# Conditioned attention layers, tanh recurrence and capacity-limited routed expert MLPs

A Trainium2 kernel in raw Bass, and a series of changes to it. Each change is traced through the code, then its result is given.

The kernel runs two attention passes over pairs of batches, then a recurrence of two time steps per turn with router logits and a dense MLP whose result is first written to `out`. In `experts`, the Pool queue scatters token rows into `xtab_d`, and the sync queue loads each expert's rows into `xe[u]` and its weights into `ew1[u]` and `ew2[u]`, with `u` the parity of the expert; the weights of experts 0 and 1 are loaded earlier, in `recurrence`. The tensor queue transposes the rows and multiplies high and low F32R parts, the scalar, vector and Pool queues make those parts, the scalar and vector queues make the hidden layer, and the vector queue adds the bias and the gathered `base[u]` rows. The Pool queue gathers `base[u]` by token and scatters `ye[u]` to `out`. Semaphores with cumulative counts order the hand-overs between queues within a stage, and DMA streams that need telling apart have a semaphore per parity or per chunk.

## The inputs

The reference program's inputs, by name, type and shape:

~~~text
x: float32 [64, 64, 256]
cond_1024: float32 [64, 256]
L0_cond_WQ_w: float32 [256, 1024]
L0_cond_WQ_b: float32 [1024]
L0_cond_WK_w: float32 [256, 1024]
L0_cond_WK_b: float32 [1024]
L0_cond_WV_w: float32 [256, 1024]
L0_cond_WV_b: float32 [1024]
L0_cond_WO_w: float32 [1024, 256]
L0_cond_WO_b: float32 [256]
L0_ffn_g_info: float32 [12, 2, 256]
L0_ffn_W_qkv: float32 [256, 768]
L0_ffn_W_proj: float32 [256, 256]
L0_ffn_b_proj: float32 [256]
L1_cond_Wx: float32 [256, 256]
L1_cond_Wh: float32 [256, 256]
L1_cond_b: float32 [256]
L1_ffn_router_w: float32 [256, 8]
L1_ffn_router_b: float32 [8]
L1_ffn_w1: float32 [8, 256, 1024]
L1_ffn_b1: float32 [8, 1024]
L1_ffn_w2: float32 [8, 1024, 256]
L1_ffn_b2: float32 [8, 256]
L1_ffn_ow1: float32 [256, 1024]
L1_ffn_ob1: float32 [1024]
L1_ffn_ow2: float32 [1024, 256]
L1_ffn_ob2: float32 [256]
~~~

## The kernel

This version passes the check below. Parts that the changes do not touch are left out, as marked.

~~~python
from contextlib import ExitStack
import numpy as np
import concourse.bass as bass
from concourse import mybir
ALU = mybir.AluOpType
ACT = mybir.ActivationFunctionType
F32 = mybir.dt.float32
F32R = mybir.dt.float32r
BF16 = mybir.dt.bfloat16
U32 = mybir.dt.uint32
X = mybir.AxisListType.X
P = 128
B, L, D = 64, 64, 256
KT = D // P
PAIRS = B // 2
H0, HD0 = 16, 64
HT = H0 * HD0 // P
H1, HD1 = 16, 16
REG = 5
W0 = L + 2
SPB = 4
NSLOT = H1 + 2
E, CAP, HID = 8, 320, 1024
FT = HID // P
STEPS2 = L // 2
XROWS = E * CAP
NEG = -1.0e30
CAPT = [(0, 128), (128, 128), (256, 64)]
def shape_constants():
# ... lines 30 to 48 left out
    tok_row = np.tile((np.arange(L) >= REG).astype(np.float32)[None], (P, 1))
# ... lines 50 to 54 left out
    e_minus = np.tile(np.arange(E, dtype=np.float32)[None] - E, (P, 1))
# ... lines 56 to 66 left out
def bc(ap, shape):
    return ap.unsqueeze(len(ap.shape)).broadcast_to(shape)
def build(nc, t, CONST_AT):
    with ExitStack() as outer:
        def sbuf(ctx, name, shape, dt=F32):
            return ctx.enter_context(nc.sbuf_tensor(name, shape, dt))
        def sem(ctx, name):
            return ctx.enter_context(nc.semaphore(name))
# ... lines 75 to 80 left out
        avw_d = nc.dram_tensor("avw_d", [B * H0, D], F32).ap()
        x1_d = nc.dram_tensor("x1_d", [B, L, D], F32).ap()
        xtab_d = nc.dram_tensor("xtab_d", [XROWS + B * L, D + 1], F32).ap()
# ... lines 84 to 113 left out
def star_pass(nc, c, sbuf, sem, t, const, ident, ident_h, consts, qgblk, fq, fk, fv, sims, avw_d, xtab_d):
# ... lines 115 to 131 left out
    with ExitStack() as s:
# ... lines 133 to 139 left out
        pst = s.enter_context(nc.psum_tensor("pst", [P, 2, 512], F32))
        psa = s.enter_context(nc.psum_tensor("psa", [P, 2, 512], F32))
        psv = s.enter_context(nc.psum_tensor("psv", [B, 4, 512], F32))
# ... lines 143 to 164 left out
        def _(sp):
            for done, pieces in loads:
                for dst, src in pieces:
                    with nc.allow_non_contiguous_dma(reason="bias columns"):
                        sp.dma_start(dst, src).then_inc(done, 16)
            sp.wait_ge(unused_set, 1)
            parts = XROWS // P // 4
            for n in range(parts):
                sp.dma_start(xtab_d[n * 4 * P:(n + 1) * 4 * P].rearrange("(p r) d -> p (r d)", p=P),
                             unused[:].rearrange("p r d -> p (r d)")).then_inc(filled, 16)
            sp.wait_ge(avw_done, H0 // 2)
            sp.dma_start(avw_d.rearrange("(b h) d -> b h d", h=H0), avw_rows).then_inc(avw_stored, 16)
            sp.wait_ge(filled, 16 * parts)
        @block.tensor
        def _(pe):
            pe.wait_ge(key_loaded, 64)
            for k in range(KT):
                m = pe.transpose(pst[:, 0, k * B:(k + 1) * B], cond[:, k * P:(k + 1) * P], ident[0:B, 0:B])
            m.then_inc(condT_ps, 1)
            pe.wait_ge(condT_done, 1)
            for w, out, ready in ((wk, psa[:, 0], ak_ps), (wv, psa[:, 1], av_ps)):
                if w is wv:
                    pe.wait_ge(wv_loaded, 48)
                for n in range(HT):
                    for k in range(KT):
                        m = pe.matmul(out[:, n * B:(n + 1) * B], w[:, k, n * P:(n + 1) * P], condT[:, k],
                                      start=(k == 0), stop=(k == KT - 1))
                m.then_inc(ready, 1)
            pe.wait_ge(g2_done, 1)
            pe.matmul(pst[:, 1, 0:KT], const("same_head"), g2[:], start=True, stop=True).then_inc(gs_ps, 1)
            pe.wait_ge(av_done, 1)
            pe.wait_ge(wo_loaded, 16)
            for n in range(H0 // 2):
                if n >= 2:
                    pe.wait_ge(avw_done, n - 1)
                for a in range(2):
                    m = pe.matmul(psv[:, 2 * (n % 2) + a, 0:D], avT[64 * a:64 * a + 64, n],
                                  wo[64 * a:64 * a + 64, n], start=True, stop=True)
                m.then_inc(avw_ps, 1)
        @block.vector
        def _(dve):
            dve.memset(unused[:], 0.0).then_inc(unused_zero, 1)
            dve.memset(kblk[:], 0.0)
            dve.memset(acond[:], 0.0).then_inc(pad_set, 1)
            dve.wait_ge(key_loaded, 64)
            dve.wait_ge(unused_zero, 1)
            dve.tensor_copy(unused[:, :, D].bitcast(U32), const("free_id")).then_inc(unused_set, 1)
            dve.tensor_copy(ident_h[:], ident)
            for n in range(SPB // 2):
                dve.tensor_copy(band_h[:, n], const("band"))
            dve.wait_ge(condT_ps, 1)
            dve.tensor_copy(condT[:].rearrange("p k b -> p (k b)"), pst[:, 0, 0:KT * B]).then_inc(condT_done, 1)
            dve.wait_ge(ak_ps, 1)
            dve.tensor_tensor(akT[:], psa[:, 0].rearrange("p (m b) -> p m b", b=B), bc(bk[:], [P, HT, B]),
                              ALU.add).then_inc(ak_done, 1)
            dve.wait_ge(wv_loaded, 48)
            dve.tensor_tensor(g2[:], g[:], g[:], ALU.mult).then_inc(g2_done, 1)
            dve.wait_ge(av_ps, 1)
            dve.tensor_tensor(avT[:], psa[:, 1].rearrange("p (m b) -> p m b", b=B), bc(bv[:], [P, HT, B]),
                              ALU.add).then_inc(av_done, 1)
            dve.wait_ge(gs_root, 1)
            dve.reciprocal(g2[:], gn[:]).then_inc(gs_inv, 1)
            dve.wait_ge(gs_inv, 1)
            dve.tensor_tensor(gn[:], g2[:], g[:], ALU.mult).then_inc(gn_done, 1)
            dve.wait_ge(gn_done, 1)
            dve.tensor_tensor(qgblk[:], headones, bc(gn[:], [P, KT, H1]), ALU.mult)
            for n in range(H0 // 2):
                dve.wait_ge(avw_ps, n + 1)
                dve.tensor_copy(avw_rows[:, 2 * n:2 * n + 2], psv[:, 2 * (n % 2):2 * (n % 2) + 2, 0:D]).then_inc(avw_done, 1)
        @block.scalar
        def _(act):
            act.wait_ge(gs_ps, 1)
            act.activation(gn[:], pst[:, 1, 0:KT], ACT.Sqrt).then_inc(gs_root, 1)
    with ExitStack() as s:
# ... lines 239 to 247 left out
        score = s.enter_context(nc.psum_tensor("score", [P, 4, 512], F32))
        bank = [s.enter_context(nc.psum_tensor(f"bank{n}", [P, 512], F32)) for n in range(4)]
# ... lines 250 to 252 left out
        S = {n: sem(s, "a_" + n) for n in names.split()}
# ... lines 254 to 262 left out
        def _(sp):
            def load(i, first=False):
                if not first:
                    sp.wait_ge(S["xT_ps"], i)
                sp.dma_start(xrow[:], t["x"][bass.ds(i * 2, 2)].rearrange("b l d -> (b l) d")).then_inc(S["x_loaded"], 16)
                if first:
                    sp.wait_ge(avw_stored, 16)
                else:
                    sp.wait_ge(S["y_ps"], i)
                sp.dma_start(avw[:], avw_d[bass.ds(i * 2 * H0, 2 * H0)]).then_inc(S["avw_loaded"], 16)
            load(0, True)
            with sp.Fori(1, PAIRS) as i:
                load(i)
        Q_BANK, K_BANK = (1, 3), (2, 0)
        W_BANK, A_BANK, ATT_BANK, Y_BANK = (1, 3), 2, (1, 3), 0
        V_BANK, F_BANK, FV_BANK, X_BANK, SIM_BANK = (2, 1, 3, 2), 0, 1, 3, 2
# ... lines 279 to 527 left out
        def _(pool):
            def condition_keys(i, first=False):
                if not first:
                    pool.wait_ge(S["v_ps"], i * 4)
                for a in range(2):
                    m = pool.tensor_tensor(kblk[:, :, :, a * (2 * L + 1)], akT[:, :, bass.ds(i * 2, 2)],
                                           bc(upper_lower[a].broadcast_to([P, HT]), [P, HT, 2]), ALU.mult)
                m.then_inc(S["ak_set"], 1)
            def normalise(i):
                for half in range(2):
                    pool.wait_ge(S["inv_done"], i * 2 + half + 1)
                    pool.wait_ge(S["pT_ps"], i * 2)
                    for a in range(2):
                        heads = slice(8 * half + a, 8 * half + 8, 2)
                        m = pool.tensor_tensor(pkey[:, heads], prob[:, heads, 1 - a:1 - a + L], bc(sm[:, heads], [P, 4, L]), ALU.mult)
                    m.then_inc(S["prob_done"], 1)
                pool.wait_ge(S["aT_ps"], i)
                for a in range(2):
                    m = pool.tensor_tensor(aw[:, a::2], prob[:, a::2, a * L], sm[:, a::2], ALU.mult)
                m.then_inc(S["aw_done"], 1)
                pool.wait_ge(S["aw_done"], i + 1)
                for q in range(2):
                    m = pool.tensor_tensor(acond[:, q * H0:(q + 1) * H0], aw[:], upper_lower[q].broadcast_to([P, H0]), ALU.mult)
                m.then_inc(S["acond_done"], 1)
            def keep_q(i):
                pool.wait_ge(S["fq_done"], i + 1)
                pool.tensor_copy(fq[:, :, bass.ds(i * P, P)], qs[:]).then_inc(S["fq_kept"], 1)
            condition_keys(0, True)
            normalise(0)
            with pool.Fori(0, PAIRS - 1) as i:
                condition_keys(i + 1)
                normalise(i + 1)
                keep_q(i)
            keep_q(PAIRS - 1)
def classes(nc, c, sbuf, sem, const, ident, sims, key_bias, reg_bias):
# ... lines 563 to 573 left out
    ps = c.enter_context(nc.psum_tensor("cls_ps", [P, 4, 512], F32))
    ps_reg = c.enter_context(nc.psum_tensor("cls_reg", [P, 2, 512], F32))
    ps_s = c.enter_context(nc.psum_tensor("cls_s", [P, 512], F32))
# ... lines 577 to 581 left out
    def _(act):
        act.activation(root[:], sims[:, :, H1:2 * H1], ACT.Sqrt).then_inc(rooted, 1)
    @block.tensor
    def _(pe):
        pe.wait_ge(ext_done, 1)
        pe.transpose(ps_s[0:2, 0:P], ext[:], ident).then_inc(extT_ps, 1)
        pe.wait_ge(end_set, 1)
        pe.matmul(ps_s[:, P:P + 2], ones2[:], endrow[:], start=True, stop=True).then_inc(end_ps, 1)
        pe.wait_ge(diag_done, 1)
        for n in range(4):
            m = pe.matmul(ps[:, n], seq_h[:], diag[:, 8 * n:8 * n + 8].rearrange("p a b -> p (a b)"), start=True, stop=True)
        m.then_inc(key_ps, 1)
        for n in range(8):
            if n >= 1:
                pe.wait_ge(reg_done, n)
            for q in range(2):
                m = pe.matmul(ps_reg[:, q, 0:4 * L], first_h[:, q],
                              diag[:, 4 * n:4 * n + 4].rearrange("p a b -> p (a b)"), start=True, stop=True)
            m.then_inc(reg_ps, 1)
    @block.vector
    def _(dve):
# ... lines 603 to 622 left out
        dve.tensor_reduce(ext[:, 0:1], low[:], X, ALU.max)
        dve.tensor_reduce(ext[:, 1:2], high[:], X, ALU.max).then_inc(ext_done, 1)
        dve.wait_ge(extT_ps, 1)
        then(dve.tensor_reduce(ends[:], ps_s[0:2, 0:P], X, ALU.max))
# ... lines 627 to 649 left out
def masked_pass(nc, c, sbuf, sem, t, const, ident, ident_h, fq, fk, fv, key_bias, reg_bias, x1T, x1_d):
# ... lines 651 to 668 left out
    score = c.enter_context(nc.psum_tensor("mscore", [P, 3, 512], F32))
    pt = [c.enter_context(nc.psum_tensor(f"mpt{n}", [P, 512], F32)) for n in range(2)]
    pr = c.enter_context(nc.psum_tensor("mpr", [P, 512], F32))
    po = c.enter_context(nc.psum_tensor("mpo", [P, 512], F32))
    px = c.enter_context(nc.psum_tensor("mpx", [P, 512], F32))
# ... lines 674 to 676 left out
    S = {n: sem(c, "m_" + n) for n in names.split()}
# ... lines 678 to 681 left out
    def _(sp):
        sp.dma_start(wp[:], t["L0_ffn_W_proj"].rearrange("(k p) n -> p k n", p=P)).then_inc(S["w_loaded"], 16)
        sp.dma_start(bp[:], t["L0_ffn_b_proj"].partition_broadcast(P)).then_inc(S["w_loaded"], 16)
        def step(i):
            sp.wait_ge(S["xb_done"], i)
            sp.dma_start(xrow[:], t["x"][bass.ds(i * 2, 2)].rearrange("b l d -> (b l) d")).then_inc(S["x_loaded"], 16)
            sp.wait_ge(S["x1_done"], i + 1)
            sp.dma_start(x1_d[bass.ds(i * 2, 2)].rearrange("b l d -> (b l) d"), x1[:]).then_inc(S["stored"], 16)
        step(0)
        with sp.Fori(1, PAIRS) as i:
            step(i)
        sp.wait_ge(S["stored"], 16 * PAIRS)
    def half_blocks(eng, i, k):
        for s in range(2):
# ... lines 696 to 699 left out
    def _(pool):
        def stage(i):
            pool.wait_ge(S["s_ps"], i)
            for k in range(KT):
                for s in range(2):
                    m = pool.tensor_tensor(rq[:, k, s, 0:8 * REG].rearrange("p (h r) -> p h r", r=REG), bc(head8, [P, 8, REG]),
                                           fq[:, k, bass.ds(i * P + s * L, REG)].unsqueeze(1).broadcast_to([P, 8, REG]), ALU.mult)
            m.then_inc(S["rq_set"], 1)
            half_blocks(pool, i, 1)
        def normalise(i):
            pool.wait_ge(S["inv_done"], i + 1)
            pool.wait_ge(S["pT_ps"], i * 3)
            pool.tensor_tensor(pkey[:], prob[:], bc(sm[:], [P, NSLOT, L]), ALU.mult).then_inc(S["prob_done"], 1)
        def residual(i):
            pool.wait_ge(S["x_loaded"], i * 16 + 16)
            pool.wait_ge(S["x1_done"], i)
            pool.tensor_tensor(xb[:], xrow[:], bp[:], ALU.add).then_inc(S["xb_done"], 1)
        pool.memset(rq[:], 0.0).then_inc(S["pads"], 1)
        pool.memset(vblk[:], 0.0).then_inc(S["pads"], 1)
        pool.wait_ge(S["pads"], 2)
        pool.wait_ge(S["w_loaded"], 32)
        stage(0)
        stage(1)
        normalise(0)
        def step(i, last=False):
            if not last:
                stage(i + 2)
            residual(i)
            normalise(i + 1)
        step(0)
        step(1)
        with pool.Fori(2, PAIRS - 2) as i:
            step(i)
        step(PAIRS - 2, True)
        residual(PAIRS - 1)
    @block.tensor
    def _(pe):
# ... lines 737 to 792 left out
        scores(1)
        def step(i, first=False, last=False):
            transposed(i)
            if not first:
# ... lines 797 to 809 left out
    def _(dve):
# ... lines 811 to 813 left out
        def softmax_max(i):
            dve.wait_ge(S["s_ps"], i + 1)
            dve.tensor_reduce(mx[:], sflat, X, ALU.max).then_inc(S["max_done"], 1)
        def softmax_sub(i):
            dve.wait_ge(S["max_done"], i + 1)
# ... lines 819 to 825 left out
        def registers(i):
# ... lines 827 to 839 left out
            dve.wait_ge(S["radd_done"], i + 1)
            dve.tensor_scalar(o, reg[:], 0.5, None, ALU.mult).then_inc(S["reg_done"], 1)
        def residual(i):
            dve.wait_ge(S["x_ps"], i + 1)
            dve.wait_ge(S["xb_done"], i + 1)
            dve.wait_ge(S["x1T_ps"], i)
            dve.wait_ge(S["stored"], i * 16)
            dve.tensor_tensor(x1[:], px[:, 0:D], xb[:], ALU.add).then_inc(S["x1_done"], 1)
        blocks(0)
# ... lines 849 to 851 left out
        softmax_sum(0)
        def step(i, first=False, last=False):
            softmax_max(i + 1)
            if not first:
# ... lines 856 to 870 left out
    def _(act):
# ... lines 872 to 874 left out
        def queries(i):
            act.wait_ge(S["s_ps"], i)
            act.copy(kp[:], fk[:, :, bass.ds(i * P, P)]).then_inc(S["k_set"], 1)
            act.copy(q[:], fq[:, :, bass.ds(i * P, P)]).then_inc(S["q_set"], 1)
        def stage_v(i):
            act.wait_ge(S["r_ps"], i)
            act.copy(v[:], fv[:, bass.ds(i, 1)].rearrange("p a b -> p (a b)")).then_inc(S["v_set"], 1)
        def values(i):
            act.wait_ge(S["v_set"], i + 1)
# ... lines 884 to 909 left out
        exps(0)
        def step(i, first=False, last=False):
            if not last:
                queries(i + 2)
# ... lines 914 to 929 left out
def recurrence(nc, c, sbuf, sem, t, const, ident, x1T, h_rows, logits, x1_d, x1_rows, ew1, ew2, eb1, e_loaded):
# ... lines 931 to 933 left out
    rw = sbuf(c, "rw", [P, KT, E])
    rbias, ob2 = sbuf(c, "rbias", [P, E]), sbuf(c, "ob2", [P, D])
    cond = sbuf(c, "rcond", [B, D])
    h = [sbuf(c, f"h{u}", [P, KT, 2 * B]) for u in range(2)]
    hid = sbuf(c, "ohid", [P, FT, P])
    hid_hi, hid_lo = sbuf(c, "ohid_hi", [P, FT, P], F32R), sbuf(c, "ohid_lo", [P, FT, P], F32R)
    ow2_hi, ow2_lo = sbuf(c, "ow2_hi", [P, FT, D], F32R), sbuf(c, "ow2_lo", [P, FT, D], F32R)
    y = sbuf(c, "oy", [P, D])
    ph = [[c.enter_context(nc.psum_tensor(f"ph{u}{m}", [P, 512], F32)) for m in range(KT)] for u in range(2)]
    pm = [c.enter_context(nc.psum_tensor(f"pm{n}", [P, 512], F32)) for n in range(2)]
    py = c.enter_context(nc.psum_tensor("py", [P, 512], F32))
    pr = c.enter_context(nc.psum_tensor("prow", [P, 512], F32))
    names = ("loaded rest_loaded base_done condT_ps h0_done h_ps h_done hid_ps hid_done hi_done lo_done ow2_hi_done ow2_lo_done y_ps y_done stored row_ps row_done logit_done")
    S = {n: sem(c, "r_" + n) for n in names.split()}
    x1_loaded = [sem(c, f"r_x1_loaded{n}") for n in range(4)]
    block = c.enter_context(nc.Block())
    def by_parity(ap, par, j, n):
        return ap.rearrange("b (j r) d -> b j r d", r=2)[:, bass.ds(j, n), par]
    CHUNK = STEPS2 // 4
    @block.sync
    def _(sp):
        loads = [
            (cond[:], t["cond_1024"]), (wx[:], t["L1_cond_Wx"].rearrange("(k p) n -> p k n", p=P)),
            (wh[:], t["L1_cond_Wh"].rearrange("(k p) n -> p k n", p=P)),
            (b[:], t["L1_cond_b"].rearrange("(m p) -> p m", p=P)),
        ]
        rest = [
            (ob1[:], t["L1_ffn_ob1"].rearrange("(m p) -> p m", p=P)),
            (rw[:], t["L1_ffn_router_w"].rearrange("(k p) n -> p k n", p=P)),
            (rbias[:], t["L1_ffn_router_b"].partition_broadcast(P)), (ob2[:], t["L1_ffn_ob2"].partition_broadcast(P)),
            (ow1[:], t["L1_ffn_ow1"].rearrange("(k p) n -> p k n", p=P)),
            (ow2[:], t["L1_ffn_ow2"].rearrange("(k p) n -> p k n", p=P)),
        ]
        for what, done in ((loads, "loaded"), (rest, "rest_loaded")):
            for dst, src in what:
                with nc.allow_non_contiguous_dma(reason="bias columns"):
                    sp.dma_start(dst, src).then_inc(S[done], 16)
        for n in range(4):
            for par in range(2):
                sp.dma_start(x1_rows[64 * par:64 * par + 64, n * CHUNK:(n + 1) * CHUNK],
                             by_parity(x1_d, par, n * CHUNK, CHUNK)).then_inc(x1_loaded[n], 16)
        for e in range(2):
            load_expert(nc, sp, t, e, ew1[e], ew2[e], eb1[e], e_loaded[e])
        with sp.Fori(0, STEPS2) as j:
            sp.wait_ge(S["y_done"], j + 1)
            for par in range(2):
                sp.dma_start(by_parity(t["out"], par, j, 1).rearrange("b j d -> b (j d)"),
                             y[64 * par:64 * par + 64]).then_inc(S["stored"], 16)
        sp.wait_ge(S["stored"], 32 * STEPS2)
    @block.gpsimd
    def _(pool):
        pool.wait_ge(S["rest_loaded"], 96)
        for n in range(4):
            pool.wait_ge(x1_loaded[n], 32)
            with pool.Fori(n * CHUNK, (n + 1) * CHUNK) as j:
                row = x1_rows[:, bass.ds(j, 1)].rearrange("p a d -> p (a d)")
                pool.tensor_tensor(row, row, ob2[:], ALU.add).then_inc(S["base_done"], 1)
    @block.tensor
    def _(pe):
        def inputs(j, u):
            for m in range(KT):
                for k in range(KT):
                    pe.matmul(ph[u][m][:, 0:P], wx[:, k, m * P:(m + 1) * P],
                              x1T[:, k, bass.ds(j * 2, 2)].rearrange("p t b -> p (t b)"),
                              start=(k == 0), stop=(k == KT - 1), skip_group_check=True)
        def step(j, u, par, first=False):
            src, o = (h[1 - u], B) if par == 0 else (h[u], 0)
            if first:
                pe.wait_ge(S["h0_done"], 1)
            else:
                pe.wait_ge(S["h_done"], j * 4 + 2 * par)
            for k in range(KT):
                for m in range(KT):
                    ins = pe.matmul(ph[u][m][:, par * B:(par + 1) * B], wh[:, k, m * P:(m + 1) * P], src[:, k, o:o + B],
                                    start=False, stop=True, skip_group_check=True)
                    if k == KT - 1:
                        ins.then_inc(S["h_ps"], 1)
        def mlp_up(j, u):
            pe.wait_ge(S["h_done"], j * 4 + 4)
            pe.wait_ge(S["hid_done"], j * 8)
            for half in range(2):
                for n in range(4):
                    for k in range(KT):
                        f = 4 * half + n
                        m = pe.matmul(pm[half][:, n * P:(n + 1) * P], ow1[:, k, f * P:(f + 1) * P], h[u][:, k],
                                      start=(k == 0), stop=(k == KT - 1))
                m.then_inc(S["hid_ps"], 1)
        def rows_and_logits(j, u):
            pe.wait_ge(S["row_done"], j)
            pe.wait_ge(S["logit_done"], j)
            for k in range(KT):
                m = pe.transpose(pr[:, k * P:(k + 1) * P], h[u][:, k], ident)
            for k in range(KT):
                m = pe.matmul(pr[:, D:D + E], h[u][:, k], rw[:, k], start=(k == 0), stop=(k == KT - 1))
            m.then_inc(S["row_ps"], 1)
        def mlp_down(j):
            pe.wait_ge(S["y_done"], j)
            pe.wait_ge(S["hi_done"], j + 1)
            pe.wait_ge(S["lo_done"], j + 1)
            for f in range(FT):
                pe.matmul(py[:, 0:D], hid_lo[:, f], ow2_hi[:, f], start=(f == 0), stop=False)
                pe.matmul(py[:, 0:D], hid_hi[:, f], ow2_lo[:, f], start=False, stop=False)
                m = pe.matmul(py[:, 0:D], hid_hi[:, f], ow2_hi[:, f], start=False, stop=(f == FT - 1))
            m.then_inc(S["y_ps"], 1)
        pe.wait_ge(S["loaded"], 64)
        for k in range(KT):
            m = pe.transpose(py[:, k * B:(k + 1) * B], cond[:, k * P:(k + 1) * P], ident[0:B, 0:B])
        m.then_inc(S["condT_ps"], 1)
        inputs(0, 0)
        step(0, 0, 0, True)
        step(0, 0, 1)
        def pair(j, u, first=False):
# ... lines 1046 to 1050 left out
            if not first:
                mlp_down(j - 2)
        pe.wait_ge(S["rest_loaded"], 96)
        pair(1, 1, True)
        pe.wait_ge(S["ow2_lo_done"], 1)
        with pe.Fori(1, STEPS2 // 2) as n:
            for u in range(2):
# ... lines 1058 to 1063 left out
    def _(act):
        act.wait_ge(S["loaded"], 64)
        act.wait_ge(S["condT_ps"], 1)
        act.copy(h[1][:, :, B:], py[:, 0:KT * B].rearrange("p (k b) -> p k b", b=B)).then_inc(S["h0_done"], 1)
        def split(j):
            act.wait_ge(S["hid_done"], j * 8 + 8)
            act.wait_ge(S["y_ps"], j)
            act.copy(hid_hi[:], hid[:]).then_inc(S["hi_done"], 1)
        def tanh(n, u):
            for par in range(2):
                for m in range(KT):
                    act.wait_ge(S["h_ps"], n * 8 + (4 * u + 2 * par + m + 1))
                    act.activation(h[u][:, m, par * B:(par + 1) * B], ph[u][m][:, par * B:(par + 1) * B], ACT.Tanh,
                                   bias=b[:, m:m + 1]).then_inc(S["h_done"], 1)
        tanh(0, 0)
        tanh(0, 1)
        act.wait_ge(S["rest_loaded"], 96)
        act.copy(ow2_hi[:], ow2[:]).then_inc(S["ow2_hi_done"], 1)
        split(0)
        with act.Fori(1, STEPS2 // 2) as n:
            for u in range(2):
                tanh(n, u)
                split(n * 2 + u - 1)
        split(STEPS2 - 1)
    @block.vector
    def _(dve):
        def two_steps(j):
            dve.wait_ge(S["lo_done"], j)
            for half in range(2):
                dve.wait_ge(S["hid_ps"], j * 2 + half + 1)
                for n in range(4):
                    f = 4 * half + n
                    dve.tensor_scalar(hid[:, f], pm[half][:, n * P:(n + 1) * P], ob1[:, f:f + 1], 0.0,
                                      ALU.add, ALU.max).then_inc(S["hid_done"], 1)
            dve.wait_ge(S["row_ps"], j + 1)
            dve.tensor_copy(h_rows[:, bass.ds(j, 1), 0:D].rearrange("p a d -> p (a d)"), pr[:, 0:D]).then_inc(S["row_done"], 1)
            dve.tensor_tensor(logits[:, bass.ds(j, 1)].rearrange("p a e -> p (a e)"), pr[:, D:D + E], rbias[:],
                              ALU.add).then_inc(S["logit_done"], 1)
        def low(j):
            dve.wait_ge(S["y_ps"], j)
            dve.wait_ge(S["hi_done"], j + 1)
            dve.tensor_tensor(hid_lo[:], hid[:], hid_hi[:].bitcast(F32), ALU.subtract).then_inc(S["lo_done"], 1)
        def out(j):
            dve.wait_ge(S["y_ps"], j + 1)
            dve.wait_ge(S["stored"], j * 32)
            dve.wait_ge(S["base_done"], j + 1)
            dve.tensor_tensor(y[:], py[:, 0:D], x1_rows[:, bass.ds(j, 1)].rearrange("p a d -> p (a d)"),
                              ALU.add).then_inc(S["y_done"], 1)
        dve.tensor_copy(h_rows[:, :, D].bitcast(U32), const("tok"))
        dve.wait_ge(S["rest_loaded"], 96)
        two_steps(0)
        dve.wait_ge(S["ow2_hi_done"], 1)
        dve.tensor_tensor(ow2_lo[:], ow2[:], ow2_hi[:].bitcast(F32), ALU.subtract).then_inc(S["ow2_lo_done"], 1)
        low(0)
        with dve.Fori(1, STEPS2) as j:
            two_steps(j)
            out(j - 1)
            low(j)
        out(STEPS2 - 1)
def load_expert(nc, eng, t, e, w1, w2, b1, loaded):
    eng.dma_start(w1, t["L1_ffn_w1"][bass.ds(e, 1)].rearrange("a (k p) n -> p (a k) n", p=P)).then_inc(loaded, 16)
    eng.dma_start(w2, t["L1_ffn_w2"][bass.ds(e, 1)].rearrange("a (k p) n -> p (a k) n", p=P)).then_inc(loaded, 16)
    with nc.allow_non_contiguous_dma(reason="bias columns"):
        eng.dma_start(b1[:], t["L1_ffn_b1"][bass.ds(e, 1)].rearrange("a (m p) -> p (a m)", p=P)).then_inc(loaded, 16)
def experts(nc, c, sbuf, sem, t, const, ident, h_rows, logits, x1_d, xtab_d, fv, x1T, ew1, ew2, eb1,
            e_loaded):
    big = [P, STEPS2, E]
    eq, cand, hot, count, rank = (sbuf(c, n, big) for n in ("eq", "cand", "hot", "count", "rank"))
    top, eid, pos, ok, slot, gap = (sbuf(c, n, [P, STEPS2]) for n in ("top", "eid", "pos", "ok", "slot", "gap"))
    ones = sbuf(c, "ones", [P, STEPS2])
    idx, ids = sbuf(c, "idx", [P, STEPS2], U32), sbuf(c, "ids", [P, E, 3], U32)
    def cut(room, at, shape):
        n = int(np.prod(shape))
        names = " ".join("abcd"[:len(shape)])
        return room[:, at:at + n].rearrange(f"p ({names}) -> p {names}", **dict(zip("abcd", shape)))
    v_room, x_room = fv[:].rearrange("p j d -> p (j d)"), x1T[:].rearrange("p k t b -> p (k t b)")
    b2 = cut(v_room, 0, (E, D))
    ye = [cut(v_room, (E + 3 * u) * D, (3, D)) for u in range(2)]
    hT = cut(v_room, (E + 6) * D, (FT, CAP))
    xe = [cut(x_room, 3 * u * (D + 1), (3, D + 1)) for u in range(2)]
    base = [cut(x_room, 6 * (D + 1) + 3 * u * D, (3, D)) for u in range(2)]
    w1_hi, w1_lo = (sbuf(c, n, [P, KT, HID], F32R) for n in ("ew1_hi", "ew1_lo"))
    w2_hi, w2_lo = (sbuf(c, n, [P, FT, D], F32R) for n in ("ew2_hi", "ew2_lo"))
    xT_hi, xT_lo = sbuf(c, "xeT_hi", [P, KT, CAP], F32R), sbuf(c, "xeT_lo", [P, KT, CAP], F32R)
    hT_hi, hT_lo = sbuf(c, "ehT_hi", [P, FT, CAP], F32R), sbuf(c, "ehT_lo", [P, FT, CAP], F32R)
    pxT = c.enter_context(nc.psum_tensor("pxT", [P, KT, 512], F32))
    phid = [c.enter_context(nc.psum_tensor(f"phid{n}", [P, 512], F32)) for n in range(4)]
    pyo = [c.enter_context(nc.psum_tensor(f"pyo{n}", [P, 512], F32)) for n in range(2)]
    names = ("b2_loaded hot_done rank_ps idx_done base_zero ids_kept scattered xT_ps xT_hi xT_lo hid_ps hid_act hid_dve "
             "hid_hi hid_lo w1_hi w1_lo w2_hi w2_lo y_ps b2_done y_done")
    S = {n: sem(c, "e_" + n) for n in names.split()}
    step = sem(c, "e_step")
    x_loaded = [sem(c, f"e_x_loaded{u}") for u in range(2)]
    base_loaded = [sem(c, f"e_base_loaded{u}") for u in range(2)]
    y_stored = [sem(c, f"e_y_stored{u}") for u in range(2)]
    block = c.enter_context(nc.Block())
    x1_table, out_table = (a.rearrange("b l d -> (b l) d") for a in (x1_d, t["out"]))
    @block.sync
    def _(sp):
        sp.dma_start(b2.rearrange("p e d -> p (e d)"),
                     t["L1_ffn_b2"].rearrange("e d -> (e d)").partition_broadcast(P)).then_inc(S["b2_loaded"], 16)
        sp.wait_ge(S["scattered"], 16 * STEPS2)
        def load_rows(e, u):
            sp.dma_start(xe[u][:, 0:2], xtab_d[bass.ds(e * CAP, 2 * P)].rearrange("(n p) d -> p n d", p=P)).then_inc(x_loaded[u], 16)
            sp.dma_start(xe[u][0:64, 2], xtab_d[bass.ds(e * CAP + 2 * P, 64)]).then_inc(x_loaded[u], 16)
        for u in range(2):
            load_rows(u, u)
        with sp.Fori(0, E // 2 - 1) as n:
            for u in range(2):
                e = n * 2 + u
                sp.wait_ge(S["w1_lo"], e + 1)
                sp.wait_ge(S["w2_lo"], e + 1)
                sp.wait_ge(S["hid_act"], e * 4 + 4)
                sp.wait_ge(S["hid_dve"], e * 4 + 4)
                load_expert(nc, sp, t, e + 2, ew1[u], ew2[u], eb1[u], e_loaded[u])
                sp.wait_ge(S["xT_ps"], e + 1)
                sp.wait_ge(S["ids_kept"], e * 2 + 2)
                load_rows(e + 2, u)
    @block.gpsimd
    def _(pool):
        last_token = pool.to_reg(B * L - 1)
        def low_second(e, u):
            pool.wait_ge(S["w2_hi"], e + 1)
            pool.tensor_tensor(w2_lo[:], ew2[u], w2_hi[:].bitcast(F32), ALU.subtract).then_inc(S["w2_lo"], 1)
        def token(e, i, w):
            return bass.IndirectOffsetOnAxis(ids[0:w, e, i:i + 1], 0)
        def residual(e):
            u = e % 2
            pool.wait_ge(S["ids_kept"], e * 2 + 2)
            pool.wait_ge(S["y_done"], max(e - 1, 0) * 3)
            for i, (o, w) in enumerate(CAPT):
                pool.indirect_dma_start(base[u][0:w, i], None, x1_table, token(e, i, w), bounds_check=last_token,
                                        oob_is_err=False).then_inc(base_loaded[u], 16)
        def rows_out(e):
            u = e % 2
            for i, (o, w) in enumerate(CAPT):
                pool.wait_ge(S["y_done"], 3 * e + i + 1)
                pool.indirect_dma_start(out_table, token(e, i, w), ye[u][0:w, i], None, bounds_check=last_token,
                                        oob_is_err=False).then_inc(y_stored[u], 16)
        for u in range(2):
            pool.memset(base[u], 0.0).then_inc(S["base_zero"], 1)
        low_second(0, 0)
        pool.wait_ge(S["idx_done"], 1)
        for j in range(STEPS2):
            pool.indirect_dma_start(xtab_d, bass.IndirectOffsetOnAxis(idx[:, j:j + 1], 0), h_rows[:, j], None).then_inc(S["scattered"], 16)
        pool.wait_ge(S["base_zero"], 2)
        residual(0)
        residual(1)
        for e in range(1, E):
            low_second(e, e % 2)
            rows_out(e - 1)
            if e + 1 < E:
                residual(e + 1)
        rows_out(E - 1)
        for u in range(2):
            pool.wait_ge(y_stored[u], 48 * (E // 2))
    @block.tensor
    def _(pe):
        pe.wait_ge(S["hot_done"], 1)
        flat = "p j e -> p (j e)"
        pe.matmul(pxT[:, 0, 0:STEPS2 * E], const("same_b"), count[:].rearrange(flat), start=True, stop=False)
        pe.matmul(pxT[:, 0, 0:STEPS2 * E], const("drop"), hot[:].rearrange(flat), start=False, stop=False)
        pe.matmul(pxT[:, 0, 0:STEPS2 * E], const("before"),
                  count[:, STEPS2 - 1].unsqueeze(1).broadcast_to(big), start=False, stop=True).then_inc(S["rank_ps"], 1)
        pe.wait_ge(S["idx_done"], 1)
        def turn(e, n, u):
            pe.wait_ge(x_loaded[u], n * 32 + 32)
            pe.wait_ge(S["xT_lo"], e)
            for k in range(KT):
                for i, (o, w) in enumerate(CAPT):
                    m = pe.transpose(pxT[:, k, o:o + w], xe[u][0:w, i, k * P:(k + 1) * P], ident[0:w, 0:w])
            m.then_inc(S["xT_ps"], 1)
        def up(e, n, u):
            for part in ("xT_hi", "xT_lo", "w1_hi", "w1_lo"):
                pe.wait_ge(S[part], e + 1)
            for f in range(FT):
                pe.wait_ge(S["hid_act"] if f % 2 == 0 else S["hid_dve"], e * 4 + max(f // 2 - 1, 0))
                for k in range(KT):
                    hi, lo = w1_hi[:, k, f * P:(f + 1) * P], w1_lo[:, k, f * P:(f + 1) * P]
                    pe.matmul(phid[f % 4][:, 0:CAP], lo, xT_hi[:, k], start=(k == 0), stop=False)
                    pe.matmul(phid[f % 4][:, 0:CAP], hi, xT_lo[:, k], start=False, stop=False)
                    m = pe.matmul(phid[f % 4][:, 0:CAP], hi, xT_hi[:, k], start=False, stop=(k == KT - 1))
                m.then_inc(S["hid_ps"], 1)
        def down(e, u):
            pe.wait_ge(S["w2_hi"], e + 1)
            pe.wait_ge(S["w2_lo"], e + 1)
            for i, (o, w) in enumerate(CAPT):
                pe.wait_ge(S["b2_done"], e * 3 + max(i - 1, 0))
                out = pyo[0 if i != 1 else 1][0:w, 0:D]
                for f in range(FT):
# ... lines 1254 to 1259 left out
                    m = pe.matmul(out, hi, w2_hi[:, f], start=False, stop=(f == FT - 1))
                m.then_inc(S["y_ps"], 1)
        turn(0, 0, 0)
        def two(n):
# ... lines 1264 to 1276 left out
    def _(act):
        def high_first(e, u, n):
            act.wait_ge(e_loaded[u], n * 48 + 48)
            act.wait_ge(S["hid_ps"], e * FT)
            act.copy(w1_hi[:], ew1[u]).then_inc(S["w1_hi"], 1)
        def high_rows(e):
            act.wait_ge(S["xT_ps"], e + 1)
            act.copy(xT_hi[:], pxT[:, :, 0:CAP]).then_inc(S["xT_hi"], 1)
        def high_second(e, u):
            act.wait_ge(S["y_ps"], e * 3)
            act.copy(w2_hi[:], ew2[u]).then_inc(S["w2_hi"], 1)
        def hidden(e, u):
            for f in range(FT):
                if f % 2 == 0:
                    act.wait_ge(S["hid_ps"], e * FT + (f + 1))
                    act.activation(hT[:, f], phid[f % 4][:, 0:CAP], ACT.Relu, bias=eb1[u][:, f:f + 1]).then_inc(S["hid_act"], 1)
                    act.wait_ge(S["hid_act"], e * 4 + (f // 2 + 1))
                else:
                    act.wait_ge(S["hid_dve"], e * 4 + (f // 2 + 1))
                act.copy(hT_hi[:, f], hT[:, f]).then_inc(S["hid_hi"], 1)
        def one(n, u, last=False):
            e = n * 2 + u
            hidden(e, u)
            if not last:
                high_first(e + 1, 1 - u, n + u)
                high_rows(e + 1)
                high_second(e + 1, 1 - u)
        high_first(0, 0, 0)
        high_second(0, 0)
        high_rows(0)
        with act.Fori(0, E // 2 - 1) as n:
            one(n, 0)
            one(n, 1)
        one(E // 2 - 1, 0)
        one(E // 2 - 1, 1, True)
    @block.vector
    def _(dve):
# ... lines 1314 to 1326 left out
        for n in range(E):
            m = dve.tensor_tensor_scan(count[:, :, n], ones[:], hot[:, :, n], 0.0, ALU.mult, ALU.add)
        m.then_inc(S["hot_done"], 1)
        dve.wait_ge(S["rank_ps"], 1)
        then(dve.tensor_tensor(rank[:], hot[:], pxT[:, 0, 0:STEPS2 * E].rearrange("p (j e) -> p j e", e=E), ALU.mult))
        then(dve.tensor_reduce(pos[:], rank[:], X, ALU.add))
        then(dve.tensor_scalar(ok[:], pos[:], float(CAP), None, ALU.is_lt))
        then(dve.tensor_scalar(slot[:], eid[:], float(E), float(CAP), ALU.add, ALU.mult))
        then(dve.tensor_tensor(slot[:], slot[:], pos[:], ALU.add))
        then(dve.tensor_tensor(gap[:], slot[:], const("own"), ALU.subtract))
        then(dve.tensor_tensor(gap[:], gap[:], ok[:], ALU.mult))
        dve.tensor_tensor(idx[:], gap[:], const("own"), ALU.add).then_inc(S["idx_done"], 1)
        dve.wait_ge(S["b2_loaded"], 16)
        def low_rows(e, u):
            dve.wait_ge(S["xT_hi"], e + 1)
            dve.tensor_tensor(xT_lo[:], pxT[:, :, 0:CAP], xT_hi[:].bitcast(F32), ALU.subtract).then_inc(S["xT_lo"], 1)
            for i, w in ((slice(0, 2), P), (slice(2, 3), 64)):
                dve.tensor_copy(ids[0:w, bass.ds(e, 1), i].rearrange("p a i -> p (a i)"),
                                xe[u][0:w, i, D].bitcast(U32)).then_inc(S["ids_kept"], 1)
        def one(n, u, last=False):
            e = n * 2 + u
            for f in range(FT):
                if f % 2 == 1:
                    dve.wait_ge(S["hid_ps"], e * FT + (f + 1))
                    dve.tensor_scalar(hT[:, f], phid[f % 4][:, 0:CAP], eb1[u][:, f:f + 1], 0.0, ALU.add, ALU.max).then_inc(S["hid_dve"], 1)
                if f > 0:
                    low(e, f - 1)
            low(e, FT - 1)
            if not last:
                low_first(e + 1, 1 - u)
            for i, (o, w) in enumerate(CAPT):
                if i == 1 and not last:
                    low_rows(e + 1, 1 - u)
                dve.wait_ge(S["y_ps"], e * 3 + (i + 1))
                dve.wait_ge(y_stored[u], n * 48)
                dve.tensor_tensor(ye[u][0:w, i], pyo[0 if i != 1 else 1][0:w, 0:D],
                                  b2[0:w, bass.ds(e, 1)].rearrange("p a d -> p (a d)"), ALU.add).then_inc(S["b2_done"], 1)
                dve.wait_ge(S["b2_done"], e * 3 + (i + 1))
                dve.wait_ge(base_loaded[u], n * 48 + 48)
                dve.tensor_tensor(ye[u][0:w, i], ye[u][0:w, i], base[u][0:w, i], ALU.add).then_inc(S["y_done"], 1)
        def low(e, f):
            dve.wait_ge(S["hid_hi"], e * FT + (f + 1))
            dve.tensor_tensor(hT_lo[:, f], hT[:, f], hT_hi[:, f].bitcast(F32), ALU.subtract).then_inc(S["hid_lo"], 1)
        def low_first(e, u):
            dve.wait_ge(S["w1_hi"], e + 1)
            dve.tensor_tensor(w1_lo[:], ew1[u], w1_hi[:].bitcast(F32), ALU.subtract).then_inc(S["w1_lo"], 1)
        low_first(0, 0)
        low_rows(0, 0)
        one(0, 0)
        one(0, 1)
        with dve.Fori(1, E // 2 - 1) as n:
            one(n, 0)
            one(n, 1)
        one(E // 2 - 1, 0)
        one(E // 2 - 1, 1, True)
_NAMES = ["x", "cond_1024", "L0_cond_WQ_w", "L0_cond_WQ_b", "L0_cond_WK_w", "L0_cond_WK_b", "L0_cond_WV_w",
          "L0_cond_WV_b", "L0_cond_WO_w", "L0_cond_WO_b", "L0_ffn_g_info", "L0_ffn_W_qkv", "L0_ffn_W_proj",
          "L0_ffn_b_proj", "L1_cond_Wx", "L1_cond_Wh", "L1_cond_b", "L1_ffn_router_w", "L1_ffn_router_b", "L1_ffn_w1",
          "L1_ffn_b1", "L1_ffn_w2", "L1_ffn_b2", "L1_ffn_ow1", "L1_ffn_ob1", "L1_ffn_ow2", "L1_ffn_ob2"]
def kernel(**inputs):
# ... lines 1387 to 1393 left out
    for name, a in given.items():
        arrays["in_" + name] = a
        tensors[name] = nc.dram_tensor("in_" + name, a.shape, mybir.dt.from_np(a.dtype), kind="ExternalInput").ap()
    tensors["out"] = nc.dram_tensor("out_0", (B, L, D), F32, kind="ExternalOutput").ap()
# ... lines 1398 to 1400 left out
~~~

## The check

Each version is built for the chip and then run in the instruction-level simulator with its race detector on. The run must end, and the outputs must be finite and agree with the reference within bounds. A version can fail by a data race (a PSUM bank conflict among them), a semaphore race, a deadlock, NaN or inf, wrong values, a read of memory that it has not written, or a refusal by the build. The simulator fills memory that was never written with NaN and refuses most reads of bytes that still belong to an earlier tile.

## Change 1, to the kernel above

~~~diff
--- before.py
+++ after.py
@@ -1176,8 +1176,7 @@
                 sp.wait_ge(S["hid_act"], e * 4 + 4)
                 sp.wait_ge(S["hid_dve"], e * 4 + 4)
                 load_expert(nc, sp, t, e + 2, ew1[u], ew2[u], eb1[u], e_loaded[u])
-                sp.wait_ge(S["xT_ps"], e + 1)
-                sp.wait_ge(S["ids_kept"], e * 2 + 2)
+                sp.wait_ge(y_stored[u], n * 48 + 48)
                 load_rows(e + 2, u)
     @block.gpsimd
     def _(pool):
~~~

Before `load_rows(e + 2, u)`, the sync queue now waits for `y_stored[u]` to reach `n * 48 + 48` instead of waiting on `xT_ps` and `ids_kept`. Two things are to be checked: whether that count implies that every read of `xe[u]` for expert `e` has finished, and whether the stores that raise `y_stored[u]` can complete without anything the sync queue issues after this wait.

Each of the three scatters of `rows_out(e)` raises `y_stored[u]` by 16, so expert `e = n * 2 + u` brings it to `n * 48 + 48`; expert `e + 2` adds nothing before its rows are loaded. `xe[u]` is read by the transposes of `turn`, raising `xT_ps`, and the copies of `low_rows`, raising `ids_kept`. `low_rows` waits for `xT_hi`, which `high_rows` raises after `xT_ps` at `e + 1`. `residual(e)` waits for `ids_kept` at `e * 2 + 2` ahead of `rows_out(e)` on the Pool queue, so both reads precede the scatters.

Ahead of `rows_out(e)` stand `residual(e + 1)` and `low_second(e + 1)`, and `one` runs `low_rows(e + 1, 1 - u)`. These use expert `e + 1`, loaded one pass earlier or before the loop. `turn(e + 2)` waits for `xT_lo` at `e + 2`, raised only after `y_ps` reaches `e * 3 + 1`, so in a kernel that ends it follows `down(e)`. The scatters need nothing issued behind this wait.

Verdict: it passes the check.

Result: the version passed the check.

## Change 2, on top of change 1

This one passes the check and is taken as given; later changes start from it.

~~~diff
--- before.py
+++ after.py
@@ -1131,7 +1131,7 @@
     eq, cand, hot, count, rank = (sbuf(c, n, big) for n in ("eq", "cand", "hot", "count", "rank"))
     top, eid, pos, ok, slot, gap = (sbuf(c, n, [P, STEPS2]) for n in ("top", "eid", "pos", "ok", "slot", "gap"))
     ones = sbuf(c, "ones", [P, STEPS2])
-    idx, ids = sbuf(c, "idx", [P, STEPS2], U32), sbuf(c, "ids", [P, E, 3], U32)
+    idx = sbuf(c, "idx", [P, STEPS2], U32)
     def cut(room, at, shape):
         n = int(np.prod(shape))
         names = " ".join("abcd"[:len(shape)])
@@ -1184,20 +1184,18 @@
         def low_second(e, u):
             pool.wait_ge(S["w2_hi"], e + 1)
             pool.tensor_tensor(w2_lo[:], ew2[u], w2_hi[:].bitcast(F32), ALU.subtract).then_inc(S["w2_lo"], 1)
-        def token(e, i, w):
-            return bass.IndirectOffsetOnAxis(ids[0:w, e, i:i + 1], 0)
-        def residual(e):
-            u = e % 2
-            pool.wait_ge(S["ids_kept"], e * 2 + 2)
-            pool.wait_ge(S["y_done"], max(e - 1, 0) * 3)
+        def token(u, i, w):
+            return bass.IndirectOffsetOnAxis(xe[u][0:w, i, D:D + 1].bitcast(U32), 0)
+        def residual(u, n):
+            pool.wait_ge(x_loaded[u], n * 32 + 32)
+            pool.wait_ge(S["y_done"], n * 6 + 3 * u)
             for i, (o, w) in enumerate(CAPT):
-                pool.indirect_dma_start(base[u][0:w, i], None, x1_table, token(e, i, w), bounds_check=last_token,
+                pool.indirect_dma_start(base[u][0:w, i], None, x1_table, token(u, i, w), bounds_check=last_token,
                                         oob_is_err=False).then_inc(base_loaded[u], 16)
-        def rows_out(e):
-            u = e % 2
+        def rows_out(u, n):
             for i, (o, w) in enumerate(CAPT):
-                pool.wait_ge(S["y_done"], 3 * e + i + 1)
-                pool.indirect_dma_start(out_table, token(e, i, w), ye[u][0:w, i], None, bounds_check=last_token,
+                pool.wait_ge(S["y_done"], n * 6 + (3 * u + i + 1))
+                pool.indirect_dma_start(out_table, token(u, i, w), ye[u][0:w, i], None, bounds_check=last_token,
                                         oob_is_err=False).then_inc(y_stored[u], 16)
         for u in range(2):
             pool.memset(base[u], 0.0).then_inc(S["base_zero"], 1)
@@ -1206,14 +1204,12 @@
         for j in range(STEPS2):
             pool.indirect_dma_start(xtab_d, bass.IndirectOffsetOnAxis(idx[:, j:j + 1], 0), h_rows[:, j], None).then_inc(S["scattered"], 16)
         pool.wait_ge(S["base_zero"], 2)
-        residual(0)
-        residual(1)
+        residual(0, 0)
         for e in range(1, E):
             low_second(e, e % 2)
-            rows_out(e - 1)
-            if e + 1 < E:
-                residual(e + 1)
-        rows_out(E - 1)
+            residual(e % 2, e // 2)
+            rows_out((e - 1) % 2, (e - 1) // 2)
+        rows_out(1, E // 2 - 1)
         for u in range(2):
             pool.wait_ge(y_stored[u], 48 * (E // 2))
     @block.tensor
@@ -1336,12 +1332,9 @@
         then(dve.tensor_tensor(gap[:], gap[:], ok[:], ALU.mult))
         dve.tensor_tensor(idx[:], gap[:], const("own"), ALU.add).then_inc(S["idx_done"], 1)
         dve.wait_ge(S["b2_loaded"], 16)
-        def low_rows(e, u):
+        def low_rows(e):
             dve.wait_ge(S["xT_hi"], e + 1)
             dve.tensor_tensor(xT_lo[:], pxT[:, :, 0:CAP], xT_hi[:].bitcast(F32), ALU.subtract).then_inc(S["xT_lo"], 1)
-            for i, w in ((slice(0, 2), P), (slice(2, 3), 64)):
-                dve.tensor_copy(ids[0:w, bass.ds(e, 1), i].rearrange("p a i -> p (a i)"),
-                                xe[u][0:w, i, D].bitcast(U32)).then_inc(S["ids_kept"], 1)
         def one(n, u, last=False):
             e = n * 2 + u
             for f in range(FT):
@@ -1353,15 +1346,14 @@
             low(e, FT - 1)
             if not last:
                 low_first(e + 1, 1 - u)
+                low_rows(e + 1)
             for i, (o, w) in enumerate(CAPT):
-                if i == 1 and not last:
-                    low_rows(e + 1, 1 - u)
                 dve.wait_ge(S["y_ps"], e * 3 + (i + 1))
                 dve.wait_ge(y_stored[u], n * 48)
+                dve.wait_ge(base_loaded[u], n * 48 + 48)
                 dve.tensor_tensor(ye[u][0:w, i], pyo[0 if i != 1 else 1][0:w, 0:D],
                                   b2[0:w, bass.ds(e, 1)].rearrange("p a d -> p (a d)"), ALU.add).then_inc(S["b2_done"], 1)
                 dve.wait_ge(S["b2_done"], e * 3 + (i + 1))
-                dve.wait_ge(base_loaded[u], n * 48 + 48)
                 dve.tensor_tensor(ye[u][0:w, i], ye[u][0:w, i], base[u][0:w, i], ALU.add).then_inc(S["y_done"], 1)
         def low(e, f):
             dve.wait_ge(S["hid_hi"], e * FT + (f + 1))
@@ -1370,7 +1362,7 @@
             dve.wait_ge(S["w1_hi"], e + 1)
             dve.tensor_tensor(w1_lo[:], ew1[u], w1_hi[:].bitcast(F32), ALU.subtract).then_inc(S["w1_lo"], 1)
         low_first(0, 0)
-        low_rows(0, 0)
+        low_rows(0)
         one(0, 0)
         one(0, 1)
         with dve.Fori(1, E // 2 - 1) as n:
~~~

## Change 3, on top of change 2

~~~diff
--- before.py
+++ after.py
@@ -943,9 +943,8 @@
     pm = [c.enter_context(nc.psum_tensor(f"pm{n}", [P, 512], F32)) for n in range(2)]
     py = c.enter_context(nc.psum_tensor("py", [P, 512], F32))
     pr = c.enter_context(nc.psum_tensor("prow", [P, 512], F32))
-    names = ("loaded rest_loaded base_done condT_ps h0_done h_ps h_done hid_ps hid_done hi_done lo_done ow2_hi_done ow2_lo_done y_ps y_done stored row_ps row_done logit_done")
+    names = ("loaded rest_loaded x1_loaded base_done condT_ps h0_done h_ps h_done hid_ps hid_done hi_done lo_done ow2_hi_done ow2_lo_done y_ps y_done stored row_ps row_done logit_done")
     S = {n: sem(c, "r_" + n) for n in names.split()}
-    x1_loaded = [sem(c, f"r_x1_loaded{n}") for n in range(4)]
     block = c.enter_context(nc.Block())
     def by_parity(ap, par, j, n):
         return ap.rearrange("b (j r) d -> b j r d", r=2)[:, bass.ds(j, n), par]
@@ -971,7 +970,7 @@
         for n in range(4):
             for par in range(2):
                 sp.dma_start(x1_rows[64 * par:64 * par + 64, n * CHUNK:(n + 1) * CHUNK],
-                             by_parity(x1_d, par, n * CHUNK, CHUNK)).then_inc(x1_loaded[n], 16)
+                             by_parity(x1_d, par, n * CHUNK, CHUNK)).then_inc(S["x1_loaded"], 16)
         for e in range(2):
             load_expert(nc, sp, t, e, ew1[e], ew2[e], eb1[e], e_loaded[e])
         with sp.Fori(0, STEPS2) as j:
@@ -984,7 +983,7 @@
     def _(pool):
         pool.wait_ge(S["rest_loaded"], 96)
         for n in range(4):
-            pool.wait_ge(x1_loaded[n], 32)
+            pool.wait_ge(S["x1_loaded"], 32 * (n + 1))
             with pool.Fori(n * CHUNK, (n + 1) * CHUNK) as j:
                 row = x1_rows[:, bass.ds(j, 1)].rearrange("p a d -> p (a d)")
                 pool.tensor_tensor(row, row, ob2[:], ALU.add).then_inc(S["base_done"], 1)
@@ -1149,7 +1148,7 @@
     pxT = c.enter_context(nc.psum_tensor("pxT", [P, KT, 512], F32))
     phid = [c.enter_context(nc.psum_tensor(f"phid{n}", [P, 512], F32)) for n in range(4)]
     pyo = [c.enter_context(nc.psum_tensor(f"pyo{n}", [P, 512], F32)) for n in range(2)]
-    names = ("b2_loaded hot_done rank_ps idx_done base_zero ids_kept scattered xT_ps xT_hi xT_lo hid_ps hid_act hid_dve "
+    names = ("b2_loaded hot_done rank_ps idx_done base_zero scattered xT_ps xT_hi xT_lo hid_ps hid_act hid_dve "
              "hid_hi hid_lo w1_hi w1_lo w2_hi w2_lo y_ps b2_done y_done")
     S = {n: sem(c, "e_" + n) for n in names.split()}
     step = sem(c, "e_step")
@@ -1205,10 +1204,16 @@
             pool.indirect_dma_start(xtab_d, bass.IndirectOffsetOnAxis(idx[:, j:j + 1], 0), h_rows[:, j], None).then_inc(S["scattered"], 16)
         pool.wait_ge(S["base_zero"], 2)
         residual(0, 0)
-        for e in range(1, E):
-            low_second(e, e % 2)
-            residual(e % 2, e // 2)
-            rows_out((e - 1) % 2, (e - 1) // 2)
+        low_second(1, 1)
+        residual(1, 0)
+        rows_out(0, 0)
+        with pool.Fori(1, E // 2) as n:
+            low_second(n * 2, 0)
+            residual(0, n)
+            rows_out(1, n - 1)
+            low_second(n * 2 + 1, 1)
+            residual(1, n)
+            rows_out(0, n)
         rows_out(1, E // 2 - 1)
         for u in range(2):
             pool.wait_ge(y_stored[u], 48 * (E // 2))
~~~

The four `x1_loaded` semaphores become one with cumulative thresholds, `ids_kept` is removed, and the Pool's expert loop becomes a `Fori` over pairs. Two things are to be checked: whether `x1_loaded` at `32 * (n + 1)` implies that both loads of chunk `n` into `x1_rows` have landed, and whether the `Fori` issues `low_second`, `residual` and `rows_out` with the unrolled order and thresholds.

The sync queue issues eight loads into `x1_rows`, two per chunk, with no wait between them, and each raises `S["x1_loaded"]` by 16, to 128 in all. Each covers 64 partitions, so by the Trainium skill's page "DMA: Bandwidth & Descriptors" it runs on 16 engines, and each engine adds 1 when its own share has landed. The engines finish independently.

The Pool's first wait, with `n = 0`, asks for 32. Eight engines that have finished four loads each supply 8 * 4 = 32 while the other eight have landed nothing of chunk 0. The wait passes on later chunks' increments, `pool.tensor_tensor(row, row, ob2[:], ALU.add)` reads rows not yet loaded, and a late write can replace the sum. Only the last threshold, 128, counts every load.

The `Fori` runs `n` from 1 to 3 and issues the unrolled turns `e = 2 * n` and `2 * n + 1` in order, after turn 1 is peeled, so its thresholds match. The count at 32 does not identify chunk 0's two loads.

Verdict: it fails with a semaphore race.

Result: the version failed with a semaphore race.

~~~text
SemaphoreRace: Pool (I-2322) waits for semaphore $204 r_x1_loaded >= 32, which can be met by SP (I-2282) (incremented it to 16), SP (I-2283) (incremented it to 32) and also by SP (I-2288) (incremented it to 112), SP (I-2289) (incremented it to 128): on hardware the wait may pass after either.
~~~

## Change 4, on top of change 2

~~~diff
--- before.py
+++ after.py
@@ -1131,7 +1131,7 @@
     eq, cand, hot, count, rank = (sbuf(c, n, big) for n in ("eq", "cand", "hot", "count", "rank"))
     top, eid, pos, ok, slot, gap = (sbuf(c, n, [P, STEPS2]) for n in ("top", "eid", "pos", "ok", "slot", "gap"))
     ones = sbuf(c, "ones", [P, STEPS2])
-    idx = sbuf(c, "idx", [P, STEPS2], U32)
+    idx, ids = sbuf(c, "idx", [P, STEPS2], U32), sbuf(c, "ids", [P, E, 3], U32)
     def cut(room, at, shape):
         n = int(np.prod(shape))
         names = " ".join("abcd"[:len(shape)])
@@ -1176,7 +1176,8 @@
                 sp.wait_ge(S["hid_act"], e * 4 + 4)
                 sp.wait_ge(S["hid_dve"], e * 4 + 4)
                 load_expert(nc, sp, t, e + 2, ew1[u], ew2[u], eb1[u], e_loaded[u])
-                sp.wait_ge(y_stored[u], n * 48 + 48)
+                sp.wait_ge(S["xT_ps"], e + 1)
+                sp.wait_ge(S["ids_kept"], e * 2 + 2)
                 load_rows(e + 2, u)
     @block.gpsimd
     def _(pool):
@@ -1205,10 +1206,16 @@
             pool.indirect_dma_start(xtab_d, bass.IndirectOffsetOnAxis(idx[:, j:j + 1], 0), h_rows[:, j], None).then_inc(S["scattered"], 16)
         pool.wait_ge(S["base_zero"], 2)
         residual(0, 0)
-        for e in range(1, E):
-            low_second(e, e % 2)
-            residual(e % 2, e // 2)
-            rows_out((e - 1) % 2, (e - 1) // 2)
+        low_second(1, 1)
+        residual(1, 0)
+        rows_out(0, 0)
+        with pool.Fori(1, E // 2) as n:
+            low_second(n * 2, 0)
+            residual(0, n)
+            rows_out(1, n - 1)
+            low_second(n * 2 + 1, 1)
+            residual(1, n)
+            rows_out(0, n)
         rows_out(1, E // 2 - 1)
         for u in range(2):
             pool.wait_ge(y_stored[u], 48 * (E // 2))
@@ -1332,9 +1339,12 @@
         then(dve.tensor_tensor(gap[:], gap[:], ok[:], ALU.mult))
         dve.tensor_tensor(idx[:], gap[:], const("own"), ALU.add).then_inc(S["idx_done"], 1)
         dve.wait_ge(S["b2_loaded"], 16)
-        def low_rows(e):
+        def low_rows(e, u):
             dve.wait_ge(S["xT_hi"], e + 1)
             dve.tensor_tensor(xT_lo[:], pxT[:, :, 0:CAP], xT_hi[:].bitcast(F32), ALU.subtract).then_inc(S["xT_lo"], 1)
+            for i, w in ((slice(0, 2), P), (slice(2, 3), 64)):
+                dve.tensor_copy(ids[0:w, bass.ds(e, 1), i].rearrange("p a i -> p (a i)"),
+                                xe[u][0:w, i, D].bitcast(U32)).then_inc(S["ids_kept"], 1)
         def one(n, u, last=False):
             e = n * 2 + u
             for f in range(FT):
@@ -1346,14 +1356,15 @@
             low(e, FT - 1)
             if not last:
                 low_first(e + 1, 1 - u)
-                low_rows(e + 1)
             for i, (o, w) in enumerate(CAPT):
+                if i == 1 and not last:
+                    low_rows(e + 1, 1 - u)
                 dve.wait_ge(S["y_ps"], e * 3 + (i + 1))
                 dve.wait_ge(y_stored[u], n * 48)
-                dve.wait_ge(base_loaded[u], n * 48 + 48)
                 dve.tensor_tensor(ye[u][0:w, i], pyo[0 if i != 1 else 1][0:w, 0:D],
                                   b2[0:w, bass.ds(e, 1)].rearrange("p a d -> p (a d)"), ALU.add).then_inc(S["b2_done"], 1)
                 dve.wait_ge(S["b2_done"], e * 3 + (i + 1))
+                dve.wait_ge(base_loaded[u], n * 48 + 48)
                 dve.tensor_tensor(ye[u][0:w, i], ye[u][0:w, i], base[u][0:w, i], ALU.add).then_inc(S["y_done"], 1)
         def low(e, f):
             dve.wait_ge(S["hid_hi"], e * FT + (f + 1))
@@ -1362,7 +1373,7 @@
             dve.wait_ge(S["w1_hi"], e + 1)
             dve.tensor_tensor(w1_lo[:], ew1[u], w1_hi[:].bitcast(F32), ALU.subtract).then_inc(S["w1_lo"], 1)
         low_first(0, 0)
-        low_rows(0)
+        low_rows(0, 0)
         one(0, 0)
         one(0, 1)
         with dve.Fori(1, E // 2 - 1) as n:
~~~

The `ids` copies, the `xT_ps` and `ids_kept` waits before `load_rows`, and the earlier positions in `one` return, while `token` still reads `xe[u]` and the Pool loop becomes a `Fori`. Two things are to be checked: whether `xe[u]` holds expert `e`'s tokens until its `rows_out` has read them, and whether the `Fori` keeps the unrolled order and thresholds.

With `n = 0` and `u = 0`, `load_rows(2, 0)` overwrites `xe[0]`, token column `D` included. The sync queue waits ahead of it for `w1_lo` and `w2_lo` at 1, `hid_act` and `hid_dve` at 4, `xT_ps` at 1 and `ids_kept` at 2. `token(u, i, w)` still takes its offsets from `xe[u][0:w, i, D:D + 1]`, so the gathers of `residual(0, 0)` read that column and report in `base_loaded[0]`. `low_rows(0, 0)` raises `ids_kept` before `one(0, 0)` waits on `base_loaded`, and `low_second(0, 0)` raises `w2_lo` ahead of the gathers. None of the six counts implies a finished gather, so the load of expert 2 races with the first gather's read of expert 0's tokens.

The scatters of `rows_out(0, 0)` read the same column and are exposed too, but they wait for `y_done` and are issued later.

The `Fori`, `n` from 1 to 3, issues turns `2 * n` and `2 * n + 1` with the unrolled order and counts. The loop holds; the token column does not.

Verdict: it fails with a data race.

Result: the version failed with a data race.

~~~text
RaceCondition: Single-core race (core 0)
WRITE(x1T) without proper synchronization with prior op READ(x1T) that updates e_base_loaded0 to 16, but this WRITE only waited on e_base_loaded0 >= 0. The current op is SDMA packets on HWDGE queue of SP (qSPDynamicHW) engines 0,1,2,3,4,5,6,7,8,9,10,11,12,13,14,15 (#244 on engine 0).
Prior Instruction I-3107 :  PL DMACopy wait:S[e_y_done]>=0 out=[dt.float32@x1T_set+1542:[[8192, 128], [1, 256]]] in=[dt.float32@x1_d_set:[[256, 4096], [1, 256]], dt.uint32@x1T_set+256:[[8192, 128], [1, 1]], R[Pool_val_4095_3001]] queue=qPoolDynamic mode=Copy oob_is_err=False cce_op=AluOpType.bypass single_packet=False ant_dge_precooked=False  update:S[e_base_loaded0]+=16
[cut]
~~~
